# A change to a kernel

A Trainium2 kernel in raw Bass. Each change is traced through the code before it is run; then its result is given, and at the end why.

## The inputs

From the reference program:

~~~python
kernel_name = 'mk_audio_tower_d1_tok_audfeat1024_r4_6f4d16'
~~~

The reference program's inputs, by name, type and shape:

~~~text
x: float32 [8, 750, 256]
L0_tok_conv_w: float32 [256, 256, 2]
L0_tok_conv_b: float32 [256]
L0_tok_ln_gamma: float32 [256]
L0_tok_ln_beta: float32 [256]
L0_attn_Wq: float32 [1024, 256]
L0_attn_Wk: float32 [256, 256]
L0_attn_Wv: float32 [256, 256]
L0_attn_Wo: float32 [256, 1024]
L0_ffn_wg1: float32 [256, 64]
L0_ffn_bg1: float32 [64]
L0_ffn_wg2: float32 [64, 8]
L0_ffn_w_in: float32 [8, 256, 512]
L0_ffn_w_out: float32 [8, 512, 256]
~~~

## The kernel

This version passes the check below. Parts that the changes do not touch are left out, as marked.

~~~python
import concourse.bass as bass
from concourse import mybir
from contextlib import ExitStack
F32 = mybir.dt.float32
F32R = mybir.dt.float32r
I32 = mybir.dt.int32
U32 = mybir.dt.uint32
ALU = mybir.AluOpType
ACT = mybir.ActivationFunctionType
AX = mybir.AxisListType
BATCHES, FRAMES, DM = 8, 750, 256
SEQ = FRAMES // 2
P = 128
TT = -(-SEQ // P)
LAST = SEQ - (TT - 1) * P
QW = SEQ + SEQ % 2
TOK = BATCHES * SEQ
HEADS, KV, HD = 16, 4, 64
PAIRS = HEADS // 2
# ... lines 20 to 23 left out
EXPERTS, HID, TOPK, GATE = 8, 512, 2, 64
CAP = TOK + P
ROW = DM + 2
FT = (TOK * TOPK + EXPERTS * (P - 1)) // P
NOWHERE = EXPERTS * CAP
# ... lines 29 to 35 stand in the diff
assert REG == 2 * W1 and REG <= 512
LAG = 2
NP_ = 4
LATE_PAIRS = {1: PAIRS - 2, 4: PAIRS - 1}
LOWER, UPPER = slice(0, 64), slice(64, 128)
NR = 4
# ... lines 42 to 47 stand in the diff
WO = ["w0", "w1", "w2"]
XT = ["xt0", "xt1", "xt2"]
CV = ["cv0", "cv1", "cv2"]
X2T = ["x2t0", "x2t1"]
XNT = ["xnt0", "xnt1"]
RK = ["tri", "tot"]
def jobs_of(back, front, attention=True):
# ... lines 55 to 67 left out
class Turn:
    def __init__(self, b):
        self.b = b
        self.attention = not (isinstance(b, int) and b in (-1, BATCHES))
# ... lines 72 to 80 left out
            names, self.base = jobs_of(True, self.front), b * PER_TURN
        start = 0 if not isinstance(self.base, int) else self.base % 3
# ... lines 83 to 88 stand in the diff
    def upto(self, name):
        return self.base + (self.local[name] - FIRST_JOB + 1)
# ... lines 91 to 104 left out
def sent(b):
    return b * (16 * TOPK * TT)
class Link:
    def __init__(self, sem, engine):
        self.sem, self.engine, self.n = sem, engine, 0
# ... lines 110 to 113 left out
def build(nc, x, conv_w, conv_b, gamma, beta, wq, wk, wv, wo, wg1, bg1, wg2, w_in, w_out, xs, ys, rs_dram, out):
    ctx = ExitStack()
    with ctx:
        def sem(name):
            return ctx.enter_context(nc.semaphore(name))
        def sb(stack, name, shape, dt=F32):
            return stack.enter_context(nc.sbuf_tensor(name, shape, dt))
        keep = ctx
# ... lines 122 to 152 left out
        carry = sb(keep, "carry", [P, TT + 1, EXPERTS])
        carry0 = sb(keep, "carry0", [P, EXPERTS])
# ... lines 155 to 161 left out
        padi = sb(keep, "padi", [1, EXPERTS], I32)
        cntf = sb(keep, "cntf", [P, EXPERTS])
# ... lines 164 to 176 stand in the diff
        past = sb(keep, "past", [1, FT])
        rowh = sb(keep, "rowh", [1, FT])
        table = sb(keep, "table", [1, 2, FT], I32)
        pad_rows = sb(keep, "pad_rows", [P, ROW])
        tick_dve = sb(keep, "tick_dve", [1, 1])
# ... lines 182 to 187 stand in the diff
        gamma_b = sb(early, "gamma_b", [P, DM])
        beta_b = sb(early, "beta_b", [P, DM])
        xth = sb(early, "xth", [P, TT, 2 * DM], F32R)
# ... lines 191 to 196 stand in the diff
        rstd1 = sb(early, "rstd1", [P, TT])
# ... lines 198 to 231 stand in the diff
        act_h = sb(late, "act_h", [P, 2, HID])
# ... lines 233 to 240 stand in the diff
        S_BANK, O_BANK, G_BANK = 0, 3, 5
# ... lines 242 to 249 left out
        filled = sem("filled")
        drained = sem("drained")
# ... lines 252 to 256 left out
        pv_done = sem("pv_done")
# ... lines 258 to 262 left out
        normed = sem("normed")
# ... lines 264 to 267 left out
        h1_ready = sem("h1_ready")
# ... lines 269 to 277 left out
        scattered = sem("scattered")
        dve_link = sem("dve_link")
        pool_link = sem("pool_link")
        pad_ready = sem("pad_ready")
# ... lines 282 to 288 stand in the diff
        fx_filled = sem("fx_filled")
# ... lines 290 to 297 left out
        fy_done = sem("fy_done")
# ... lines 299 to 301 left out
        fin_ready = sem("fin_ready")
# ... lines 303 to 313 stand in the diff
        @block.sync
        def _(sp):
# ... lines 316 to 327 left out
            for i, w in enumerate((wk, wv)):
                at = ST_KV + i * 2 * KV * HD
# ... lines 330 to 347 left out
            def spread_recip(n, slot):
# ... lines 349 to 351 left out
                sp.wait_ge(rsums_out, (n + 1) * 16)
# ... lines 353 to 358 stand in the diff
                    if p == 0 and not (isinstance(b, int) and b == 0):
                        spread_recip(n - 1, (p - 1) % NR)
                    spread_sums(n, p % NR)
                    if p > 0:
# ... lines 363 to 405 stand in the diff
            for b in range(BATCHES):
# ... lines 407 to 409 left out
                sp.dma_start(fin_in[0:LAST, b, TT - 1, :],
                             ys[b * SEQ + (TT - 1) * P:(b + 1) * SEQ, :]).then_inc(fin_loaded[b], 16)
        @block.gpsimd
        def _(pool):
            g = nc.gpsimd
            link = Link(pool_link, pool)
            def tick(before):
                pool.wait_ge(ticked, before + 1)
                g.tensor_tensor(tick_pool[:, :], eps_c[0:1, 0:1], eps_c[0:1, 0:1], ALU.add).then_inc(ticked, 1)
# ... lines 419 to 473 left out
            def front_affine(b):
# ... lines 475 to 477 left out
                g.tensor_tensor(h_batch(b), xsum[:, :, :],
                                beta_b[:, :].unsqueeze(1).to_broadcast([P, TT, DM]),
                                ALU.add).then_inc(h1_ready, 1)
            def front(b):
# ... lines 482 to 491 stand in the diff
                            out=xs, out_offset=bass.IndirectOffsetOnAxis(ap=slot[:, t, k:k + 1], axis=0),
                            in_=payload[:, k, t, :], in_offset=None,
                            bounds_check=EXPERTS * CAP - 1, oob_is_err=False).then_inc(scattered, 16)
            def divide(n, p):
                slot = p % NR
                pool.wait_ge(recip_in[slot], recip_uses(n, p) * 32)
                for half in range(2):
                    rows = slice(64 * half, 64 * half + 64)
# ... lines 500 to 542 left out
            turn(Turn(BATCHES - 1))
# ... lines 544 to 561 stand in the diff
            F = ACT.Copy
            for src, dst in ((conv_b, bias2), (gamma, gamma_b), (beta, beta_b)):
                act.dma_start(dst[:, :], src.partition_broadcast(P)).then_inc(consts_in, 16)
# ... lines 565 to 592 left out
            def turn(tn):
# ... lines 594 to 606 left out
                for p in range(PAIRS):
# ... lines 608 to 627 left out
                    if p == 4 and tn.back:
                        copy_rows(b - 1)
                    if p == 5 and tn.back:
# ... lines 631 to 636 stand in the diff
            def gate(tn):
                act.wait_ge(filled, tn.upto("g"))
                s.activation(gate_t[:, :], general(tn, "g", TT * P)[0:GATE, :], ACT.Gelu,
                             bias=bg1_sb[:, 0:1]).then_inc(gate_ready, 1)
# ... lines 641 to 661 stand in the diff
            def gelu(n, u):
                act.wait_ge(fh_filled, n + 1)
                s.activation(act_h[:, u % 2, :], ps[:, 2 + u % 2, :], ACT.Gelu).then_inc(gelued, 1)
            def ft_high(n, u):
                for half, cols in enumerate(HALVES):
                    act.wait_ge(ft_filled, n * 2 + (half + 1))
                    s.activation(fhh[:, u % 2, cols], ps[:, 4 + half, 0:HID // 2], F).then_inc(ft_hi, 1)
# ... lines 669 to 674 stand in the diff
                    if more or u + 2 < UNROLL:
                        fx_high(j + 2, u + 2)
# ... lines 677 to 683 stand in the diff
                act.wait_ge(fin_ready, b + 1)
# ... lines 685 to 690 left out
        def _(dve):
            v = nc.vector
            link = Link(dve_link, dve)
            def tick():
                return v.memset(tick_dve[:, :], 0.0)
# ... lines 696 to 741 left out
            def residual(tn, b):
                for t in range(TT):
                    dve.wait_ge(filled, tn.upto(WO[t]))
                    v.tensor_tensor(h_tile(b, t), general(tn, WO[t], DM), h_tile(b, t), ALU.add
                                    ).then_inc(drained, 1)
                dve.wait_ge(drained, tn.upto(WO[TT - 1]))
                moments(lambda t: h_tile(b, t), mv3, 2, stats3)
            def back_xn(b):
# ... lines 750 to 757 stand in the diff
                dve.wait_ge(filled, tn.upto("l"))
                src = general(tn, "l", TT * EXPERTS).rearrange("p (t e) -> p t e", t=TT)
                link(v.tensor_reduce(mx[:, :, :], src, AX.X, ALU.max))
                v.tensor_tensor(shifted[:, :, :], src, mx[:, :, :].to_broadcast([P, TT, EXPERTS]),
                                ALU.subtract).then_inc(shift_ready, 1)
                dve.wait_ge(shift_ready, b + 1)
                tick().then_inc(drained, 2)
            def choose(b):
# ... lines 766 to 790 left out
            def slots(tn, b):
                dve.wait_ge(filled, tn.upto("tot"))
                tot = general(tn, "tot", TT * EXPERTS).rearrange("p (t e) -> p t e", t=TT)
                tri = general(tn, "tri", TT * EXPERTS).rearrange("p (t e) -> p t e", t=TT)
                for t in range(TT):
                    link(v.tensor_tensor(carry[:, t + 1, :], carry[:, t, :], tot[:, t, :], ALU.add))
                link(v.tensor_tensor(rank[:, :, :], carry[:, 0:TT, :], tri, ALU.add))
                tick().then_inc(drained, 2)
                v.tensor_tensor(pick0[:, :, :], hot0[:, :, :], rank[:, :, :], ALU.mult)
                v.tensor_copy(carry[:, 0, :], carry[:, TT, :])
                link(v.tensor_tensor(pick1[:, :, :], hot1[:, :, :], rank[:, :, :], ALU.mult))
                v.tensor_reduce(slotf[:, :, 0:1], pick0[:, :, :], AX.X, ALU.add)
                link(v.tensor_reduce(slotf[:, :, 1:2], pick1[:, :, :], AX.X, ALU.add))
                link(v.tensor_tensor(slotg[:, :, :], slotf[:, :, :], beyond[:, :, :], ALU.add))
                v.tensor_copy(slot[:, :, :], slotg[:, :, :]).then_inc(slots_ready, 1)
# ... lines 806 to 874 left out
            def turn(tn):
                b = tn.b
                qk_low(tn)
                for p in range(PAIRS):
# ... lines 879 to 897 left out
                        front_norm(b + 1)
# ... lines 899 to 904 stand in the diff
                        if tn.back:
# ... lines 906 to 908 left out
                    if p == 5 and tn.back:
                        shift(tn, b - 1)
                        choose(b - 1)
                    if p == 6 and tn.front:
# ... lines 913 to 975 stand in the diff
                                ALU.subtract).then_inc(fx_lo, 1)
            def ft_low(n, u):
                for half, cols in enumerate(HALVES):
                    dve.wait_ge(ft_hi, n * 2 + (half + 1))
                    v.tensor_tensor(fhl[:, u % 2, cols], ps[:, 4 + half, 0:HID // 2], fhh[:, u % 2, cols].bitcast(F32),
                                    ALU.subtract).then_inc(ft_lo, 1)
            def gated(n, u, reuse):
# ... lines 983 to 993 stand in the diff
                    gated(j, u, None if head and u < 3 else i * 32 + (16 * (u // 3)))
# ... lines 995 to 1001 stand in the diff
            dve.wait_ge(fin_clear, 1)
            for b in range(BATCHES):
# ... lines 1004 to 1006 left out
                v.tensor_tensor(o, o, h_batch(b), ALU.add).then_inc(fin_ready, 1)
        @block.tensor
        def _(pe):
# ... lines 1010 to 1015 stand in the diff
                    pe.wait_ge(drained, n - 2)
# ... lines 1017 to 1021 left out
            def transposes(tn):
                for t in range(TT):
                    claim(tn, XT[t])
                    dst = general(tn, XT[t])
# ... lines 1026 to 1081 left out
            def values(n, p):
                pe.wait_ge(masked, n + 1)
                buf = prob[:, p % NP_, :]
                for half in range(2):
# ... lines 1086 to 1088 left out
                    dst = ps[:, O_BANK + half, :]
# ... lines 1090 to 1093 left out
                    t_.matmul(dst[:, 2 * P:QW], vo[0:LAST, 2, g, :], r[0:LAST, W0:REG],
                              start=False, stop=True).then_inc(pv_done, 1)
            def output(tn, b):
                pe.wait_ge(normed, (b + 1) * PAIRS)
                for t in range(TT):
                    claim(tn, WO[t])
                    rows = P if t < TT - 1 else QW - t * P
                    for c in range(PAIRS):
# ... lines 1102 to 1110 stand in the diff
                        last = t_.transpose(dst[:, t * P:(t + 1) * P], payload[:, 0, t, c * P:(c + 1) * P],
                                            ident[:, :])
                    last.then_inc(filled, 1)
            def router_hidden(tn, b):
                claim(tn, "g")
                pe.wait_ge(drained, tn.upto(X2T[1]))
                for c in range(2):
                    last = t_.matmul(general(tn, "g", TT * P)[0:GATE, :], wg1_sb[:, c, :], x2t[:, c, :],
                                     start=(c == 0), stop=(c == 1))
                last.then_inc(filled, 1)
            def router_logits(tn, b):
                claim(tn, "l")
                pe.wait_ge(gate_ready, b + 1)
                for t in range(TT):
                    last = t_.matmul(general(tn, "l")[:, t * EXPERTS:(t + 1) * EXPERTS],
                                     gate_t[:, t * P:(t + 1) * P], wg2_sb[:, :], start=True, stop=True)
                last.then_inc(filled, 1)
            def counts(tn, b):
                pe.wait_ge(chosen_ready, b + 1)
                for name, m in (("tri", before_m), ("tot", ones_m)):
                    claim(tn, name)
                    t_.matmul(general(tn, name, TT * EXPERTS), m[:, :],
                              chosen[:, :, :].rearrange("p t e -> p (t e)"), start=True, stop=True
                              ).then_inc(filled, 1)
# ... lines 1135 to 1177 left out
            turns(pe.Fori, turn)
# ... lines 1179 to 1189 stand in the diff
                    pe.wait_ge(fx_lo, n - 1)
# ... lines 1191 to 1194 left out
            def up(n, u, e):
                pe.wait_ge(fx_lo, n + 1)
                if not isinstance(n, int) or n >= 2:
# ... lines 1198 to 1204 stand in the diff
                for half in range(2):
                    if not isinstance(n, int) or n >= 1:
                        pe.wait_ge(ft_lo, n * 2 + (half - 1))
                    for c in (2 * half, 2 * half + 1):
                        last = t_.transpose(ps[:, 4 + half, c % 2 * P:(c % 2 + 1) * P],
# ... lines 1210 to 1235 stand in the diff
                        up(j + 1, u + 1, after)
                    if more or u + 2 < UNROLL:
                        row_transposes(j + 2, u + 2, i if u + 2 < UNROLL else i + 1)
                    down(j, u, e)
                    e = after
            pe.wait_ge(table_ready, 1)
# ... lines 1242 to 1249 stand in the diff
def kernel(x, L0_tok_conv_w, L0_tok_conv_b, L0_tok_ln_gamma, L0_tok_ln_beta, L0_attn_Wq, L0_attn_Wk, L0_attn_Wv,
# ... lines 1251 to 1277 left out
    xs = nc.dram_tensor("expert_rows", (NOWHERE + P, ROW), F32).ap()
# ... lines 1279 to 1284 left out
~~~

## The check

Each version is built for the chip and then run in the instruction-level simulator with its race detector on. The run must end, and the outputs must be finite and agree with the reference within bounds. A version can fail by a data race, a semaphore race, a deadlock, NaN or inf, wrong values, a read of memory that it has not written, or a refusal by the build. The simulator fills memory that was never written with NaN and refuses most reads of bytes that still belong to an earlier tile.

## Change 1, to the kernel above

~~~diff
--- before.py
+++ after.py
@@ -29,7 +29,13 @@
 OFF = 1 << 20
 UNROLL = 6
 HALVES = (slice(0, HID // 2), slice(HID // 2, HID))
-EARLY_EXPERTS = 4
+LISTED = BATCHES - 2
+FIRST = 24
+REST = FT - FIRST
+EW = 4 * 2 * HID
+DURING = 4
+assert FIRST % UNROLL == 0 and FIRST > 2 * UNROLL
+assert P * FIRST + EXPERTS * (P - 1) <= LISTED * SEQ * TOPK
 assert FT % UNROLL == 0 and TT == 3 and SEQ <= WINDOW + P
 W0, W1, W2 = QW, QW - P, QW - 2 * P
 REG = W0 + W2
@@ -42,6 +48,9 @@
 SR = 8
 SW = QW // SR
 assert QW % SR == 0
+AT_TRANSPOSES, AT_HIDDEN, AT_LOGITS, AT_SLOTS = 2, 4, 5, 7
+SPLITS = [(e, half) for e in range(EXPERTS) for half in range(2)]
+SPLIT_FROM = 4
 EARLY_Q = 6
 QKV = ["k0", "k1"] + [f"q{j}" for j in range(EARLY_Q)] + ["v0", "v1", "v2"]
 LATE_QS = [f"q{j}" for j in range(EARLY_Q, PAIRS)]
@@ -83,6 +92,8 @@
         self.local = {name: k for k, name in enumerate(names)}
         self.bank_start = start
     def bank(self, name):
+        if not self.attention and self.b == BATCHES and name not in WO:
+            return 2
         return (self.bank_start + self.local[name]) % 3
     def before(self, name):
         return self.base + (self.local[name] - FIRST_JOB)
@@ -164,13 +175,15 @@
         cnti = sb(keep, "cnti", [P, EXPERTS], I32)
         cnts = sb(keep, "cnts", [P, EXPERTS], I32)
         tilesf = sb(keep, "tilesf", [P, EXPERTS])
+        starts = sb(keep, "starts", [P, EXPERTS])
+        done = sb(keep, "done", [P, EXPERTS])
+        onward = sb(keep, "onward", [P, EXPERTS])
         ends = sb(keep, "ends", [P, EXPERTS])
         lag_rows = sb(keep, "lag_rows", [P, EXPERTS])
         iota_j = sb(keep, "iota_j", [1, FT])
         tile_j = sb(keep, "tile_j", [1, FT])
         total1 = sb(keep, "total1", [1, 1])
         over = sb(keep, "over", [1, FT, EXPERTS])
-        overw = sb(keep, "overw", [1, FT, EXPERTS])
         expf = sb(keep, "expf", [1, FT])
         rowf = sb(keep, "rowf", [1, FT])
         rowg = sb(keep, "rowg", [1, FT])
@@ -182,6 +195,10 @@
         tick_pool = sb(keep, "tick_pool", [1, 1])
         eps_c = sb(keep, "eps_c", [P, TT])
         early = ExitStack()
+        qs = sb(early, "qs", [P, 2, PAIRS, QW], F32R)
+        kh = sb(early, "kh", [P, KV, TT * P], F32R)
+        kl = sb(early, "kl", [P, KV, TT * P], F32R)
+        scores_bytes = 4 * (2 * PAIRS * QW + 2 * KV * TT * P)
         x_sb = sb(early, "x_sb", [P, TT, 2 * DM])
         xsum = sb(early, "xsum", [P, TT, DM])
         bias2 = sb(early, "bias2", [P, DM])
@@ -191,6 +208,14 @@
         xtl = sb(early, "xtl", [P, TT, 2 * DM], F32R)
         y_sb = sb(early, "y_sb", [P, TT, DM])
         xn = y_sb
+        xnh = sb(early, "xnh", [P, 2, TT * P], F32R)
+        xnl = sb(early, "xnl", [P, 2, TT * P], F32R)
+        cwh = sb(early, "cwh", [P, 4, DM], F32R)
+        cwl = sb(early, "cwl", [P, 4, DM], F32R)
+        wqh = sb(early, "wqh", [P, 2, HEADS * HD], F32R)
+        wql = sb(early, "wql", [P, 2, HEADS * HD], F32R)
+        wkvh = sb(early, "wkvh", [P, 2, 2, KV * HD], F32R)
+        wkvl = sb(early, "wkvl", [P, 2, 2, KV * HD], F32R)
         stats = sb(early, "stats", [P, TT, 6])
         mv1 = sb(early, "mv1", [P, TT, 2])
         ve1 = sb(early, "ve1", [P, TT])
@@ -198,34 +223,21 @@
         mv2 = sb(early, "mv2", [P, TT, 2])
         ve2 = sb(early, "ve2", [P, TT])
         rstd2 = sb(early, "rstd2", [P, TT])
-        xnh = sb(early, "xnh", [P, 2, TT * P], F32R)
-        xnl = sb(early, "xnl", [P, 2, TT * P], F32R)
-        qs = sb(early, "qs", [P, 2, PAIRS, QW], F32R)
-        kh = sb(early, "kh", [P, KV, TT * P], F32R)
-        kl = sb(early, "kl", [P, KV, TT * P], F32R)
+        prob = sb(early, "prob", [P, NP_, 3 * REG])
         vo = sb(early, "vo", [P, TT, KV, P])
-        prob = sb(early, "prob", [P, NP_, 3 * REG])
+        causal = sb(early, "causal", [P, P])
+        win_causal = sb(early, "win_causal", [P, 2 * W2])
+        before_ring = (TT * 2 * DM + TT * DM + 3 * DM + 2 * TT * 2 * DM + TT * DM + 4 * TT * P + 8 * DM
+                       + 4 * HEADS * HD + 8 * KV * HD + NP_ * 3 * REG + TT * KV * P + P + 2 * W2 + TT * 14)
+        sb(early, "before_ring", [P, max(6 * EW - before_ring, 1)])
         ring = sb(early, "ring", [P, NR, 2, QW])
         sums = sb(early, "sums", [2 * SR, NR, SW])
         rsums = sb(early, "rsums", [2 * SR, NR, SW])
         recip = sb(early, "recip", [P, NR, QW])
         ot = sb(early, "ot", [P, PAIRS, QW])
-        cwh = sb(early, "cwh", [P, 4, DM], F32R)
-        cwl = sb(early, "cwl", [P, 4, DM], F32R)
-        wqh = sb(early, "wqh", [P, 2, HEADS * HD], F32R)
-        wql = sb(early, "wql", [P, 2, HEADS * HD], F32R)
-        wkvh = sb(early, "wkvh", [P, 2, 2, KV * HD], F32R)
-        wkvl = sb(early, "wkvl", [P, 2, 2, KV * HD], F32R)
         wo_sb = sb(early, "wo_sb", [P, PAIRS, DM])
-        causal = sb(early, "causal", [P, P])
-        win_causal = sb(early, "win_causal", [P, 2 * W2])
         early.close()
         late = ExitStack()
-        wih = sb(late, "wih", [P, EXPERTS * 2 * HID], F32R)
-        wil = sb(late, "wil", [P, EXPERTS * 2 * HID], F32R)
-        woh = sb(late, "woh", [P, EXPERTS * 4 * DM], F32R)
-        wol = sb(late, "wol", [P, EXPERTS * 4 * DM], F32R)
-        raw = sb(late, "raw", [P, 2, 2, 2 * HID])
         xt_rows = sb(late, "xt_rows", [P, UNROLL, ROW])
         fxh = sb(late, "fxh", [P, 2, 2 * P], F32R)
         fxl = sb(late, "fxl", [P, 2, 2 * P], F32R)
@@ -233,8 +245,13 @@
         fhh = sb(late, "fhh", [P, 2, HID], F32R)
         fhl = sb(late, "fhl", [P, 2, HID], F32R)
         y_rows = sb(late, "y_rows", [P, 3, DM])
+        work_bytes = 4 * (UNROLL * ROW + 4 * 2 * P + 6 * HID + 3 * DM)
+        assert work_bytes <= scores_bytes
+        sb(late, "behind_work", [P, (scores_bytes - work_bytes) // 4])
+        ew = sb(late, "ew", [P, EXPERTS * EW], F32R)
         late.close()
         final = ExitStack()
+        sb(final, "before_sums", [P, scores_bytes // 4])
         fin_in = sb(final, "fin_in", [P, BATCHES, TT, 2 * DM])
         final.close()
         ps = ctx.enter_context(nc.psum_tensor("ps", [P, 8, 512], F32))
@@ -282,7 +299,7 @@
         ticked = sem("ticked")
         pad_done = sem("pad_done")
         table_ready = sem("table_ready")
-        raw_in = [[sem(f"raw_in{i}{half}") for half in range(2)] for i in range(2)]
+        raw_in = [[sem(f"raw_in{e}_{half}") for half in range(2)] for e in range(EXPERTS)]
         exp_hi = sem("exp_hi")
         exp_lo = sem("exp_lo")
         rows_in = [sem(f"rows_in{i}") for i in range(UNROLL)]
@@ -303,11 +320,14 @@
         fin_stored = sem("fin_stored")
         block = ctx.enter_context(nc.Block())
         def general(turn, name, width=512):
-            return ps[:, G_BANK + turn.bank(name), 0:width]
+            at = 256 if not turn.attention and name == RK[1] else 0
+            return ps[:, G_BANK + turn.bank(name), at:min(at + width, 512)]
         def h_tile(b, t):
             return h_all[:, bass.ds((b * TT + t) * DM, DM)]
         def h_batch(b):
             return h_all[:, bass.ds(b * (TT * DM), TT * DM)].rearrange("p (t d) -> p t d", t=TT)
+        def weight(e, half, low):
+            return ew[:, e * EW + (2 * half + low) * 2 * HID:e * EW + (2 * half + low + 1) * 2 * HID]
         stage = prob[:, :, :].rearrange("p n c -> p (n c)")
         ST_CONV, ST_Q = 0, 4 * DM
         ST_KV = ST_Q + 2 * HEADS * HD
@@ -353,6 +373,13 @@
                 for half in range(2):
                     sp.dma_start(recip[64 * half:64 * half + 64, slot, :],
                                  rs_dram[slot, half, :].partition_broadcast(64)).then_inc(recip_in[slot], 16)
+            def load_expert(e, half):
+                if e == 0 and half == 0:
+                    sp.wait_ge(filled, Turn(BATCHES - 1).upto(LATE_QS[-1]))
+                    sp.wait_ge(h1_ready, BATCHES)
+                sp.dma_start(weight(e, half, 1).bitcast(F32).rearrange("p (c o) -> p c o", c=2 + 2 * half),
+                             (w_in, w_out)[half][e, :, :].rearrange("(c p) o -> p c o", p=P)
+                             ).then_inc(raw_in[e][half], 16)
             def turn_loads(b, load):
                 for p in range(PAIRS):
                     n = b * PAIRS + p
@@ -363,43 +390,43 @@
                         spread_recip(n - 1, (p - 1) % NR)
                     if p == 1 and load:
                         load()
+                    if isinstance(b, int) and b == BATCHES - 1:
+                        load_expert(*SPLITS[p])
             turn_loads(0, lambda: next_x(2))
             with sp.Fori(3, BATCHES) as loaded:
                 turn_loads(loaded - 2, lambda: next_x(loaded))
             turn_loads(BATCHES - 2, None)
             turn_loads(BATCHES - 1, None)
             spread_recip(BATCHES * PAIRS - 1, (PAIRS - 1) % NR)
-            last = Turn(BATCHES)
-            sp.wait_ge(filled, last.upto("w2"))
-            sp.wait_ge(drained, last.upto("w2"))
-            def load_expert(e):
-                for half, w in enumerate((w_in, w_out)):
-                    if e >= 2:
-                        sp.wait_ge(exp_lo, 2 * (e - 2) + half + 1)
-                    c = 2 if half == 0 else 4
-                    sp.dma_start(raw[:, e % 2, half, :].rearrange("p (c o) -> p c o", c=c),
-                                 w[e, :, :].rearrange("(c p) o -> p c o", p=P)).then_inc(raw_in[e % 2][half], 16)
-            for e in range(EARLY_EXPERTS):
-                load_expert(e)
-            sp.wait_ge(pad_ready, 1)
-            for e in range(EXPERTS):
-                row = sp.value_load(padi[0:1, e:e + 1], min_val=0, max_val=NOWHERE - P)
-                sp.dma_start(xs[bass.ds(row, P), :], pad_rows[:, :]).then_inc(pad_done, 16)
-            sp.wait_ge(table_ready, 1)
-            sp.wait_ge(pad_done, 16 * (EXPERTS + 1))
-            sp.wait_ge(scattered, sent(BATCHES))
             def load_rows(j, u, reuse):
                 row = sp.value_load(table[0:1, 1, bass.ds(j, 1)], min_val=0, max_val=NOWHERE)
                 if reuse is not None:
                     sp.wait_ge(y_out[u % 3], reuse)
                 sp.dma_start(xt_rows[:, u, :], xs[bass.ds(row, P), :]).then_inc(rows_in[u], 16)
+            def load_six(i):
+                for u in range(UNROLL):
+                    load_rows(i * UNROLL + u, u, i * 32 - 16 + 16 * (u // 3))
+            sp.wait_ge(pv_done, 2 * BATCHES * PAIRS)
+            for e, half in ((4, 0), (4, 1), (5, 0), (5, 1)):
+                load_expert(e, half)
+            sp.wait_ge(table_ready, 1)
+            sp.wait_ge(scattered, sent(LISTED))
             for u in range(UNROLL):
                 load_rows(u, u, None)
-            for e in range(EARLY_EXPERTS, EXPERTS):
-                load_expert(e)
-            with sp.Fori(1, FT // UNROLL) as i:
-                for u in range(UNROLL):
-                    load_rows(i * UNROLL + u, u, i * 32 - 16 + 16 * (u // 3))
+            sp.wait_ge(filled, Turn(BATCHES).upto("w2"))
+            for e, half in ((6, 0), (6, 1), (7, 0), (7, 1)):
+                load_expert(e, half)
+            with sp.Fori(1, FIRST // UNROLL) as i:
+                load_six(i)
+            sp.wait_ge(pad_ready, 1)
+            for e in range(EXPERTS):
+                row = sp.value_load(padi[0:1, e:e + 1], min_val=0, max_val=NOWHERE - P)
+                sp.dma_start(xs[bass.ds(row, P), :], pad_rows[:, :]).then_inc(pad_done, 16)
+            sp.wait_ge(table_ready, 2)
+            sp.wait_ge(pad_done, 16 * (EXPERTS + 1))
+            sp.wait_ge(scattered, sent(BATCHES))
+            with sp.Fori(FIRST // UNROLL, FT // UNROLL) as i:
+                load_six(i)
             sp.wait_ge(fin_clear, 1)
             for u in range(3):
                 sp.wait_ge(y_out[u], 16 * (FT // 3))
@@ -482,10 +509,10 @@
                 rstd(0, mv1, ve1, rstd1, b + 1)
                 front_affine(b)
                 rstd(1, mv2, ve2, rstd2, b + 1)
-            def dispatch(b):
+            def dispatch(b, tiles=0):
                 pool.wait_ge(slots_ready, b + 1)
                 pool.wait_ge(copy_ready, b + 1)
-                tick(b)
+                tick(b + tiles)
                 for t in range(TT):
                     for k in range(TOPK):
                         g.indirect_dma_start(
@@ -544,18 +571,22 @@
             late_divides(BATCHES - 1, lambda: None)
             dispatch(BATCHES - 2)
             rstd(2, mv3, ve3, rstd3, BATCHES)
-            dispatch(BATCHES - 1)
-            def scatter(j_done, u, fresh):
+            def scatter(j_done, u):
                 pool.wait_ge(fy_done, j_done)
-                tick(j_done + (BATCHES - 1))
+                last_dispatched = not isinstance(j_done, int) or j_done > AT_SLOTS + 1
+                tick(j_done + (BATCHES - 1 if last_dispatched else BATCHES - 2))
                 g.indirect_dma_start(
                     out=ys.rearrange("t (k d) -> (t k) d", k=TOPK),
                     out_offset=bass.IndirectOffsetOnAxis(ap=xt_rows[:, u, DM:DM + 1].bitcast(I32), axis=0),
                     in_=y_rows[:, u % 3, :], in_offset=None,
                     bounds_check=TOPK * TOK - 1, oob_is_err=False).then_inc(y_out[u % 3], 16)
-            with pool.Fori(0, FT // UNROLL) as i:
+            for j in range(2 * UNROLL):
+                if j == AT_SLOTS + 1:
+                    dispatch(BATCHES - 1, AT_SLOTS + 1)
+                scatter(j + 1, j % UNROLL)
+            with pool.Fori(2, FT // UNROLL) as i:
                 for u in range(UNROLL):
-                    scatter(i * UNROLL + (u + 1), u, False)
+                    scatter(i * UNROLL + (u + 1), u)
         @block.scalar
         def _(act):
             s = nc.scalar
@@ -631,6 +662,8 @@
                         router_exp(b - 1)
                     if p == 6 and tn.front:
                         xnt_hi(tn)
+                    if isinstance(b, int) and b == BATCHES - 1 and p >= SPLIT_FROM:
+                        expert_hi(*SPLITS[p - SPLIT_FROM])
             def copy_rows(b):
                 act.wait_ge(xn2_ready, b + 1)
                 s.activation(payload[:, 1, :, 0:DM], payload[:, 0, :, 0:DM], F).then_inc(copy_ready, 1)
@@ -641,21 +674,22 @@
             def router_exp(b):
                 act.wait_ge(shift_ready, b + 1)
                 s.activation(expd[:, :, :], shifted[:, :, :], ACT.Exp).then_inc(expd_ready, 1)
+            def expert_hi(e, half):
+                act.wait_ge(raw_in[e][half], 16)
+                s.activation(weight(e, half, 0), weight(e, half, 1).bitcast(F32), F).then_inc(exp_hi, 1)
             turns(act.Fori, turn)
-            def expert_hi(e):
-                for half, dst in enumerate((wih, woh)):
-                    act.wait_ge(raw_in[e % 2][half], 16 * (e // 2 + 1))
-                    s.activation(dst[:, e * 1024:(e + 1) * 1024], raw[:, e % 2, half, :], F).then_inc(exp_hi, 1)
             last = Turn(BATCHES)
             for pair in (PAIRS - 2, PAIRS - 1):
                 raise_a((BATCHES - 1) * PAIRS + pair, pair)
-            expert_hi(0)
-            copy_rows(BATCHES - 1)
-            expert_hi(1)
-            gate(last)
-            router_exp(BATCHES - 1)
-            for e in range(2, EXPERTS):
-                expert_hi(e)
+            for e, half in SPLITS[PAIRS - SPLIT_FROM:]:
+                expert_hi(e, half)
+            def beside(j):
+                if j == AT_TRANSPOSES:
+                    copy_rows(BATCHES - 1)
+                if j == AT_HIDDEN:
+                    gate(last)
+                if j == AT_LOGITS + 1:
+                    router_exp(BATCHES - 1)
             def fx_high(n, u):
                 act.wait_ge(fx_filled, n + 1)
                 s.activation(fxh[:, u % 2, :], ps[:, u % 2, 0:2 * P], F).then_inc(fx_hi, 1)
@@ -669,6 +703,8 @@
             def six(base, more):
                 for u in range(UNROLL):
                     j = base + u
+                    if isinstance(j, int):
+                        beside(j)
                     ft_high(j, u)
                     if more or u + 1 < UNROLL:
                         gelu(j + 1, u + 1)
@@ -677,7 +713,9 @@
             fx_high(0, 0)
             fx_high(1, 1)
             gelu(0, 0)
-            with act.Fori(0, FT // UNROLL - 1) as i:
+            six(0, True)
+            six(UNROLL, True)
+            with act.Fori(2, FT // UNROLL - 1) as i:
                 six(i * UNROLL, True)
             six(FT - UNROLL, False)
             for b in range(BATCHES):
@@ -750,8 +788,8 @@
                 if not isinstance(b, int) or b > 0:
                     dve.wait_ge(scattered, sent(b))
                 norm(lambda t: payload[:, 0, t, 0:DM], lambda t: h_tile(b, t), mv3, rstd3, 2, b + 1, xn2_ready)
-            def x2t_copy(tn):
-                for c in range(2):
+            def x2t_copy(tn, parts=(0, 1)):
+                for c in parts:
                     dve.wait_ge(filled, tn.upto(X2T[c]))
                     v.tensor_copy(x2t[:, c, :], general(tn, X2T[c], TT * P)).then_inc(drained, 1)
             def shift(tn, b):
@@ -899,6 +937,8 @@
                     if p == 2:
                         if tn.front:
                             front_moments(b + 1)
+                        if isinstance(b, int) and b == BATCHES - 1:
+                            first_table()
                         if tn.back:
                             residual(tn, b - 1)
                     if p == 3:
@@ -913,63 +953,102 @@
                         xnt_lo(tn, hi_count(b, PAIRS + 5))
                     if p > LAG:
                         invert(n - LAG - 1, p - LAG - 1)
-            def expert_lo(e):
-                for half, (dst, high) in enumerate(((wil, wih), (wol, woh))):
-                    dve.wait_ge(exp_hi, 2 * e + half + 1)
-                    v.tensor_tensor(dst[:, e * 1024:(e + 1) * 1024], raw[:, e % 2, half, :],
-                                    high[:, e * 1024:(e + 1) * 1024].bitcast(F32), ALU.subtract
-                                    ).then_inc(exp_lo, 1)
+                    if isinstance(b, int) and b == BATCHES - 1 and p >= SPLIT_FROM:
+                        expert_lo(*SPLITS[p - SPLIT_FROM])
+            def expert_lo(e, half):
+                dve.wait_ge(exp_hi, 2 * e + half + 1)
+                v.tensor_tensor(weight(e, half, 1), weight(e, half, 1).bitcast(F32),
+                                weight(e, half, 0).bitcast(F32), ALU.subtract).then_inc(exp_lo, 1)
+            def prefix(tiles):
+                link(v.tensor_copy(ends[:, 0:1], tiles[:, 0:1]))
+                for e in range(1, EXPERTS):
+                    link(v.tensor_tensor(ends[:, e:e + 1], ends[:, e - 1:e], tiles[:, e:e + 1], ALU.add))
+            def whole_tiles(extra):
+                link(v.tensor_tensor(cntf[:, :], carry[:, 0, :], carry0[:, :], ALU.subtract))
+                link(v.tensor_scalar(cntf[:, :], cntf[:, :], float(extra), None, ALU.add))
+                link(v.tensor_copy(cnti[:, :], cntf[:, :]))
+                link(v.tensor_scalar(cnts[:, :], cnti[:, :], 7, None, ALU.logical_shift_right))
+                link(v.tensor_copy(tilesf[:, :], cnts[:, :]))
+                link(v.tensor_scalar(lag_rows[:, :], tilesf[:, :], float(-P), float(CAP), ALU.mult, ALU.add))
+            def rows_of_tiles(n):
+                link(v.tensor_tensor(over[:, 0:n, :], ends[0:1, :].unsqueeze(1).to_broadcast([1, n, EXPERTS]),
+                                     tile_j[:, 0:n].unsqueeze(2).to_broadcast([1, n, EXPERTS]), ALU.is_le))
+                link(v.tensor_reduce(expf[:, 0:n], over[:, 0:n, :], AX.X, ALU.add))
+                link(v.tensor_tensor(over[:, 0:n, :], over[:, 0:n, :],
+                                     lag_rows[0:1, :].unsqueeze(1).to_broadcast([1, n, EXPERTS]), ALU.mult))
+                link(v.tensor_reduce(rowf[:, 0:n], over[:, 0:n, :], AX.X, ALU.add))
+                link(v.scalar_tensor_tensor(rowg[:, 0:n], tile_j[:, 0:n], float(P), rowf[:, 0:n],
+                                            ALU.mult, ALU.add))
+            def first_table():
+                whole_tiles(0)
+                prefix(tilesf)
+                link(v.tensor_copy(tile_j[:, :], iota_j[:, :]))
+                rows_of_tiles(FIRST)
+                v.tensor_copy(table[:, 0, 0:FIRST], expf[:, 0:FIRST])
+                link(v.tensor_tensor(starts[:, :], ends[:, :], tilesf[:, :], ALU.subtract))
+                v.tensor_scalar(starts[:, :], starts[:, :], float(FIRST), None, ALU.min)
+                link(v.tensor_scalar(ends[:, :], ends[:, :], float(FIRST), None, ALU.min))
+                link(v.tensor_tensor(done[:, :], ends[:, :], starts[:, :], ALU.subtract))
+                v.memset(onward[:, :], 0.0)
+                link(v.tensor_copy(table[:, 1, 0:FIRST], rowg[:, 0:FIRST]))
+                v.tensor_tensor(onward[:, 0:EXPERTS - 1], done[:, 1:EXPERTS], done[:, 0:EXPERTS - 1], ALU.subtract
+                                ).then_inc(table_ready, 1)
+                dve.wait_ge(table_ready, 1)
+            def second_table_lists():
+                v.tensor_copy(padi[:, :], carry[0:1, 0, :]).then_inc(pad_ready, 1)
+                whole_tiles(P - 1)
+                link(v.tensor_tensor(tilesf[:, :], tilesf[:, :], done[:, :], ALU.subtract))
+                v.scalar_tensor_tensor(lag_rows[:, :], done[:, :], float(P), lag_rows[:, :], ALU.mult, ALU.add)
+                prefix(tilesf)
+                link(v.scalar_tensor_tensor(lag_rows[:, :], onward[:, :], float(P), lag_rows[:, :],
+                                            ALU.mult, ALU.add))
+                link(v.tensor_scalar(total1[:, :], ends[0:1, EXPERTS - 1:EXPERTS], -1.0, None, ALU.add))
+            def second_table():
+                v.tensor_scalar(past[:, 0:REST], iota_j[:, 0:REST], total1[:, 0:1], None, ALU.is_gt)
+                link(v.tensor_scalar(tile_j[:, 0:REST], iota_j[:, 0:REST], total1[:, 0:1], None, ALU.min))
+                rows_of_tiles(REST)
+                v.tensor_copy(table[:, 0, FIRST:FT], expf[:, 0:REST])
+                link(v.tensor_scalar(rowf[:, 0:1], done[0:1, 0:1], float(P), None, ALU.mult))
+                link(v.tensor_scalar(rowg[:, 0:REST], rowg[:, 0:REST], rowf[:, 0:1], None, ALU.add))
+                link(v.scalar_tensor_tensor(rowh[:, 0:REST], past[:, 0:REST], float(NOWHERE), rowg[:, 0:REST],
+                                            ALU.mult, ALU.add))
+                link(v.tensor_scalar(rowh[:, 0:REST], rowh[:, 0:REST], float(NOWHERE), None, ALU.min))
+                v.tensor_copy(table[:, 1, FIRST:FT], rowh[:, 0:REST]).then_inc(table_ready, 1)
             turn(Turn(0))
+            before = link.n
             turn(Turn(1))
             start = link.n
+            assert start - before == LINKS, (start, before, LINKS)
             with dve.Fori(2, BATCHES - 1) as b:
                 link.n = (b - 2) * LINKS + start
                 turn(Turn(b))
             link.n = start + LINKS * (BATCHES - 3)
-            before_last = link.n
             turn(Turn(BATCHES - 1))
-            assert link.n - before_last == LINKS - 2, (link.n, before_last, LINKS)
             last_turn = Turn(BATCHES)
             last_pair = BATCHES * PAIRS - 1
             raise_b(last_pair - 1, PAIRS - 2)
             raise_b(last_pair, PAIRS - 1)
             for back in (2, 1, 0):
                 invert(last_pair - back, PAIRS - 1 - back)
+            for e, half in SPLITS[PAIRS - SPLIT_FROM:-4]:
+                expert_lo(e, half)
             residual(last_turn, BATCHES - 1)
             back_xn(BATCHES - 1)
-            expert_lo(0)
-            x2t_copy(last_turn)
-            expert_lo(1)
-            shift(last_turn, BATCHES - 1)
-            choose(BATCHES - 1)
-            slots(last_turn, BATCHES - 1)
-            v.tensor_tensor(cntf[:, :], carry[:, 0, :], carry0[:, :], ALU.subtract)
-            v.tensor_copy(padi[:, :], carry[0:1, 0, :]).then_inc(pad_ready, 1)
-            dve.wait_ge(pad_ready, 1)
-            link(v.tensor_scalar(cntf[:, :], cntf[:, :], float(P - 1), None, ALU.add))
-            link(v.tensor_copy(cnti[:, :], cntf[:, :]))
-            link(v.tensor_scalar(cnts[:, :], cnti[:, :], 7, None, ALU.logical_shift_right))
-            link(v.tensor_copy(tilesf[:, :], cnts[:, :]))
-            v.tensor_scalar(lag_rows[:, :], tilesf[:, :], float(-P), float(CAP), ALU.mult, ALU.add)
-            link(v.tensor_copy(ends[:, 0:1], tilesf[:, 0:1]))
-            for e in range(1, EXPERTS):
-                link(v.tensor_tensor(ends[:, e:e + 1], ends[:, e - 1:e], tilesf[:, e:e + 1], ALU.add))
-            link(v.tensor_scalar(total1[:, :], ends[0:1, EXPERTS - 1:EXPERTS], -1.0, None, ALU.add))
-            v.tensor_scalar(past[:, :], iota_j[:, :], total1[:, 0:1], None, ALU.is_gt)
-            link(v.tensor_scalar(tile_j[:, :], iota_j[:, :], total1[:, 0:1], None, ALU.min))
-            link(v.tensor_tensor(over[:, :, :], ends[0:1, :].unsqueeze(1).to_broadcast([1, FT, EXPERTS]),
-                                 tile_j[:, :].unsqueeze(2).to_broadcast([1, FT, EXPERTS]), ALU.is_le))
-            v.tensor_reduce(expf[:, :], over[:, :, :], AX.X, ALU.add)
-            link(v.tensor_tensor(overw[:, :, :], over[:, :, :],
-                                 lag_rows[0:1, :].unsqueeze(1).to_broadcast([1, FT, EXPERTS]), ALU.mult))
-            link(v.tensor_reduce(rowf[:, :], overw[:, :, :], AX.X, ALU.add))
-            link(v.scalar_tensor_tensor(rowg[:, :], tile_j[:, :], float(P), rowf[:, :], ALU.mult, ALU.add))
-            v.tensor_copy(table[:, 0, :], expf[:, :])
-            link(v.scalar_tensor_tensor(rowh[:, :], past[:, :], float(NOWHERE), rowg[:, :], ALU.mult, ALU.add))
-            link(v.tensor_scalar(rowh[:, :], rowh[:, :], float(NOWHERE), None, ALU.min))
-            v.tensor_copy(table[:, 1, :], rowh[:, :]).then_inc(table_ready, 1)
-            for e in range(2, EXPERTS):
-                expert_lo(e)
+            for e, half in SPLITS[-4:]:
+                expert_lo(e, half)
+            def beside(j):
+                if j in (AT_TRANSPOSES + 1, AT_TRANSPOSES + 2):
+                    x2t_copy(last_turn, (j - AT_TRANSPOSES - 1,))
+                if j == AT_LOGITS:
+                    shift(last_turn, BATCHES - 1)
+                if j == AT_LOGITS + 1:
+                    choose(BATCHES - 1)
+                if j == AT_SLOTS:
+                    slots(last_turn, BATCHES - 1)
+                if j == AT_SLOTS + 1:
+                    second_table_lists()
+                if j == AT_SLOTS + 2:
+                    second_table()
             def fx_low(n, u):
                 dve.wait_ge(fx_hi, n + 1)
                 v.tensor_tensor(fxl[:, u % 2, :], ps[:, u % 2, 0:2 * P], fxh[:, u % 2, :].bitcast(F32),
@@ -983,11 +1062,13 @@
                 if reuse is not None:
                     dve.wait_ge(y_out[u % 3], reuse)
                 dve.wait_ge(fy_filled, n + 1)
-                v.tensor_scalar(y_rows[:, u % 3, :], ps[:, 6 + u % 2, 0:DM], xt_rows[:, u % UNROLL, DM + 1:ROW],
+                v.tensor_scalar(y_rows[:, u % 3, :], ps[:, 6, 0:DM], xt_rows[:, u % UNROLL, DM + 1:ROW],
                                 None, ALU.mult).then_inc(fy_done, 1)
             def six(i, base, head, more):
                 for u in range(UNROLL):
                     j = base + u
+                    if isinstance(j, int):
+                        beside(j)
                     ft_low(j, u)
                     if more or u + 2 < UNROLL:
                         fx_low(j + 2, u + 2)
@@ -995,7 +1076,8 @@
             fx_low(0, 0)
             fx_low(1, 1)
             six(0, 0, True, True)
-            with dve.Fori(1, FT // UNROLL - 1) as i:
+            six(1, UNROLL, False, True)
+            with dve.Fori(2, FT // UNROLL - 1) as i:
                 six(i, i * UNROLL, False, True)
             six(FT // UNROLL - 1, FT - UNROLL, False, False)
             v.memset(fin_in[:, :, TT - 1, :], 0.0).then_inc(fin_clear, 1)
@@ -1010,6 +1092,10 @@
             t_ = nc.tensor
             def claim(tn, name):
                 n = tn.before(name)
+                if isinstance(n, int) and not tn.attention and tn.b == BATCHES and name not in WO:
+                    if name not in ("l", "tot"):
+                        pe.wait_ge(drained, n)
+                    return
                 if not isinstance(n, int):
                     pe.wait_ge(drained, n - 2)
                 elif n >= 3:
@@ -1102,9 +1188,21 @@
                         last = t_.matmul(general(tn, WO[t], DM)[0:rows, :], ot[:, c, t * P:t * P + rows],
                                          wo_sb[:, c, :], start=(c == 0), stop=(c == PAIRS - 1))
                     last.then_inc(filled, 1)
-            def x2_transposes(tn, b):
+            def last_output(tn):
+                for pairs in ((0, 1, 2, 3), (4, 5), (6, 7)):
+                    pe.wait_ge(normed, (BATCHES - 1) * PAIRS + (pairs[-1] + 1))
+                    for t in range(TT):
+                        if pairs[0] == 0:
+                            claim(tn, WO[t])
+                        rows = P if t < TT - 1 else QW - t * P
+                        for c in pairs:
+                            last = t_.matmul(general(tn, WO[t], DM)[0:rows, :], ot[:, c, t * P:t * P + rows],
+                                             wo_sb[:, c, :], start=(c == 0), stop=(c == PAIRS - 1))
+                        if pairs[-1] == PAIRS - 1:
+                            last.then_inc(filled, 1)
+            def x2_transposes(tn, b, parts=(0, 1)):
                 pe.wait_ge(xn2_ready, b + 1)
-                for c in range(2):
+                for c in parts:
                     claim(tn, X2T[c])
                     dst = general(tn, X2T[c], TT * P)
                     for t in range(TT):
@@ -1179,11 +1277,7 @@
             last_turn = Turn(BATCHES)
             for pair in (PAIRS - 2, PAIRS - 1):
                 values((BATCHES - 1) * PAIRS + pair, pair)
-            output(last_turn, BATCHES - 1)
-            x2_transposes(last_turn, BATCHES - 1)
-            router_hidden(last_turn, BATCHES - 1)
-            router_logits(last_turn, BATCHES - 1)
-            counts(last_turn, BATCHES - 1)
+            last_output(last_turn)
             def row_transposes(n, u, i):
                 pe.wait_ge(rows_in[u % UNROLL], (i + 1) * 16)
                 if not isinstance(n, int) or n >= 2:
@@ -1198,7 +1292,7 @@
                     pe.wait_ge(gelued, n - 1)
                 three(ps[:, 2 + u % 2, :],
                       [(fxh[:, u % 2, c * P:(c + 1) * P], fxl[:, u % 2, c * P:(c + 1) * P],
-                        wih[:, bass.ds(e * 1024 + c * HID, HID)], wil[:, bass.ds(e * 1024 + c * HID, HID)])
+                        ew[:, bass.ds(e * EW + c * HID, HID)], ew[:, bass.ds(e * EW + (2 + c) * HID, HID)])
                        for c in range(2)]).then_inc(fh_filled, 1)
             def h_transposes(n, u):
                 pe.wait_ge(gelued, n + 1)
@@ -1210,26 +1304,38 @@
                                             act_h[:, u % 2, c * P:(c + 1) * P], ident[:, :])
                     last.then_inc(ft_filled, 1)
             def down(n, u, e):
-                if not isinstance(n, int) or n >= 2:
-                    pe.wait_ge(fy_done, n - 1)
-                dst = ps[:, 6 + u % 2, 0:DM]
+                if not isinstance(n, int) or n >= 1:
+                    pe.wait_ge(fy_done, n)
+                dst = ps[:, 6, 0:DM]
                 for half in range(2):
                     pe.wait_ge(ft_lo, n * 2 + (half + 1))
                     for c in (2 * half, 2 * half + 1):
                         cols = slice(c * P, (c + 1) * P)
-                        at = bass.ds(e * 1024 + c * DM, DM)
-                        t_.matmul(dst, fhh[:, u % 2, cols], woh[:, at], start=(c == 0), stop=False)
-                        t_.matmul(dst, fhh[:, u % 2, cols], wol[:, at], start=False, stop=False)
-                        last = t_.matmul(dst, fhl[:, u % 2, cols], woh[:, at], start=False, stop=(c == 3))
+                        high = ew[:, bass.ds(e * EW + 4 * HID + c * DM, DM)]
+                        low = ew[:, bass.ds(e * EW + 6 * HID + c * DM, DM)]
+                        t_.matmul(dst, fhh[:, u % 2, cols], high, start=(c == 0), stop=False)
+                        t_.matmul(dst, fhh[:, u % 2, cols], low, start=False, stop=False)
+                        last = t_.matmul(dst, fhl[:, u % 2, cols], high, start=False, stop=(c == 3))
                 last.then_inc(fy_filled, 1)
             def expert_of(j):
                 e = pe.value_load(table[0:1, 0, bass.ds(j, 1)], min_val=0, max_val=EXPERTS - 1)
                 pe.wait_ge(exp_lo, e * 2 + 2)
                 return e
+            def beside(j):
+                if j in (AT_TRANSPOSES, AT_TRANSPOSES + 1):
+                    x2_transposes(last_turn, BATCHES - 1, (j - AT_TRANSPOSES,))
+                if j == AT_HIDDEN:
+                    router_hidden(last_turn, BATCHES - 1)
+                if j == AT_LOGITS:
+                    router_logits(last_turn, BATCHES - 1)
+                if j == AT_SLOTS:
+                    counts(last_turn, BATCHES - 1)
             def six(i, base, more):
                 e = expert_of(base)
                 for u in range(UNROLL):
                     j = base + u
+                    if isinstance(j, int):
+                        beside(j)
                     h_transposes(j, u)
                     if more or u + 1 < UNROLL:
                         after = expert_of(j + 1)
@@ -1242,8 +1348,11 @@
             row_transposes(0, 0, 0)
             row_transposes(1, 1, 0)
             up(0, 0, expert_of(0))
+            pe.wait_ge(drained, last_turn.upto("w2"))
             six(0, 0, True)
-            with pe.Fori(1, FT // UNROLL - 1) as i:
+            six(1, UNROLL, True)
+            pe.wait_ge(table_ready, 2)
+            with pe.Fori(2, FT // UNROLL - 1) as i:
                 six(i, i * UNROLL, True)
             six(FT // UNROLL - 1, FT - UNROLL, False)
 LINKS = 19
~~~

### Trace

1. The hunks, in order.
- Constants: EARLY_EXPERTS goes. LISTED=6, FIRST=24, REST=30, EW=4096, the AT_ steps and SPLITS come in.
- Turn.bank: non-WO jobs of Turn(8) go to PSUM bank 5+2=7.
- Keep buffers: starts, done and onward in, overw out.
- Early and late SBUF: reordered, a single `ew`, fin_in behind a spacer.
- raw_in: 16 semaphores. general(): "tot" at column 256.
- SP: expert loads inside turn 7, rows in two phases.
- Pool: dispatch(7) between scatters 7 and 8.
- ACT and DVE: splits inside turn 7, two tables, `beside` work.
- PE: last_output, `beside`, down in bank 6 only.

2. Constants. SEQ=375, QW=376, TOK=3000, FT=(6000+1016)//128=54. 24%6=0 and 24>12. 128·24+1016=4088 ≤ 4500. REG=376+120=496. Every assert holds.

3. SBUF map, in floats per partition behind the scores region of 9088. The `before_ring` sum is 24538, and 6·EW=24576, so the spacer is 38 and ring starts about where expert 6 starts. Expert 0 covers x_sb to part of xth; 1 reaches into xnl; 2 and 3 cover cwh to part of wkvl; 4 and 5 cover prob, vo and the masks; 6 and 7 cover ring to ot and part of wo_sb. Work is 6412 floats, at most 9088, and behind_work is 2676, so `ew` begins behind the scores. Early grows by 152 bytes, keep gains 96 and loses 1728, and late shrinks from 173104 to 167424 bytes. Space is no concern.

4. Are experts 0 to 3 loaded over live data? `load_expert(0, 0)` waits for `filled` up to q7 of turn 7 and `h1_ready` 8. The first means every earlier PE read (xth, xtl, cwh, xnh, wkvh, wqh) is finished, since matmuls complete in program order, as the Trainium skill's TensorE page states. The second covers Pool's last read of xsum and beta_b. Later loads follow on the same sequencer. No live byte is touched.

5. Can that wait close a cycle? SP stands at p=0, having issued spread_recip for pair 55 and spread_sums for pair 56. Held back are the sums of pair 57 and the reciprocal of 56. Pair 57's sums are needed by invert at the end of DVE's p=4. Pair 56's reciprocal is needed by a Pool divide, which cannot stand in front of rstd for xn2, because back_xn precedes that invert already in the old order. Ring slot 0 is rewritten only for pair 60, about p=6. LATE_PAIRS puts q7 at PE p=4, and its claim asks only `drained >= n-2`. The exact job order is left out; the printed lines show no cycle. ACT's expert_hi at p=4..7 needs SP's p=0..3, which need inverts of DVE p=3..5; these come earlier.

6. Experts 4 and 5 wait `pv_done` 128: two increments per pair over 64 pairs. Prob, vo and the masks are then spent, and so are qs and kh, under xt_rows and fxh. Experts 6 and 7 wait `filled` up to w2 of Turn(8), behind `normed` 64, so ring, recip, ot and wo_sb are spent. Each ACT write of a high part follows its own raw_in 16; DVE's in-place low follows exp_hi 2e+half+1. Order is 4, then 8, then 4 splits on both engines. PE indices `(2+c)*HID`, `4*HID` and `6*HID` match weight().

7. First table. At p=2 of turn 7 carry holds batches 0..5, since slots(6) comes later in that turn. Whole tiles number at least (4500-1016)/128, above 27, so 24 exist. SP waits `scattered >= sent(6)`=576. Can dispatch(6) increments fill that count? back_xn(6) on DVE waits for 576 before the payload is rewritten, and dispatch(6) waits for copy_ready 7, so no.

8. Loads of rows 0..23 run beside dispatch(6) and dispatch(7), which scatter into xs. Is it a DRAM race? Listed tiles contain only ranks below the six-batch count, and new ranks are above it; pad rows start at the final count. The bytes are disjoint. A detector that took the whole of xs as written would object; nothing printed settles this.

9. Second table. Row = P·j + sum of lag over earlier experts + P·done[0], with lag = CAP - P·rest + P·(done[e+1]-done[e]). This telescopes to e·CAP + P·(done[e] + j - end[e-1]), which is right. Past tiles clamp to NOWHERE=25024, exact in fp32. Unlinked writes (lag_rows, past, starts) are each followed by a linked instruction before their reader. Writes to table columns 24..53 meet only reads of columns below 24 before `table_ready` 2.

10. Link counts. The loop sets `(b - 2) * LINKS + start`; the new assert compares one full turn with 19, which the loop already relied on. Turn 7 may add links because nothing afterwards uses a symbolic count.

11. Pool ticks. Dispatches 0..6 give 7. Scatter j_done=1 passes 7, and j_done=8 passes 14. dispatch(7, 8) passes 15, j_done=9 passes 16. All agree.

12. PSUM. Bank 7: x2t0 claims after w2 is drained; x2t1 after x2t0 is copied; g after x2t1; l waits for gate_ready; tri waits for the shift ticks; tot follows tri in PE order, at columns 256..279. The tot start clears bits, not tri's data. DVE reads both after `filled` for tot. Bank 5 is first used in six(0), after drained w2. Bank 6 is guarded by `fy_done, n`. Bank 3 is free since normed 64 implies the raises. last_output interleaves groups in three distinct banks.

13. Beside steps. PE 3 needs DVE 3, which needs PE's down(2). PE 4 needs DVE 4 (x2t1). ACT 4 needs g; PE 5 needs gate; DVE 5, ACT 6, DVE 6, PE 7 and DVE 7 follow. Pool's dispatch at 8 needs slots_ready from DVE 7, and gated(8) needs from Pool only y_out of tile 5. Row 13 needs the scatter of tile 7, before dispatch(7). No cycle.

14. Reuse values: load_six(1) waits 16,16,16,32,32,32; i=4 waits 112 and 128, tiles 18..23. six(1) gated waits 32 then 48. These fit. fin_in lies over experts 0 to 2 and is cleared after the last gated. Semaphores grow by twelve.

15. Weighing: no failure follows. The riskiest access is the early read of xs beside later scatters, closed by `sp.wait_ge(scattered, sent(LISTED))` with whole tiles only. Next is the wait for q7, whose job order is partly hidden. The forecast is a pass.

Verdict before the run: it passes the check (chance of passing: 80 in 100).

### Result

The version passed the check.

## Why change 1 passed

A near version deadlocked:

~~~text
DeadlockException: Deadlock detected!
simulate(): machine quiescent with 32 timeline(s) still parked — deadlock:
  core 0 I-1309: parked on SemWait { wait: SyncWait { sync_type: semaphore, id: 189, ant_name: Some("fy_done"), wait_mode: sem_ge_imm, wait_value: Some(3), wait_reg: None }, receive_overhead_ns: 8 }
  core 0 I-2096: parked on SemWait { wait: SyncWait { sync_type: semaphore, id: 185, ant_name: Some("ft_filled"), wait_mode: sem_ge_imm, wait_value: Some(5), wait_reg: None }, receive_overhead_ns: 8 }
[cut]
~~~

From that version to this one:

~~~diff
--- before.py
+++ after.py
@@ -49,5 +49,5 @@
 SW = QW // SR
 assert QW % SR == 0
-AT_TRANSPOSES, AT_HIDDEN, AT_LOGITS, AT_SLOTS = 2, 3, 4, 6
+AT_TRANSPOSES, AT_HIDDEN, AT_LOGITS, AT_SLOTS = 2, 4, 5, 7
 SPLITS = [(e, half) for e in range(EXPERTS) for half in range(2)]
 SPLIT_FROM = 4
@@ -789,6 +789,6 @@
                     dve.wait_ge(scattered, sent(b))
                 norm(lambda t: payload[:, 0, t, 0:DM], lambda t: h_tile(b, t), mv3, rstd3, 2, b + 1, xn2_ready)
-            def x2t_copy(tn):
-                for c in range(2):
+            def x2t_copy(tn, parts=(0, 1)):
+                for c in parts:
                     dve.wait_ge(filled, tn.upto(X2T[c]))
                     v.tensor_copy(x2t[:, c, :], general(tn, X2T[c], TT * P)).then_inc(drained, 1)
@@ -1038,6 +1038,6 @@
                 expert_lo(e, half)
             def beside(j):
-                if j == AT_HIDDEN:
-                    x2t_copy(last_turn)
+                if j in (AT_TRANSPOSES + 1, AT_TRANSPOSES + 2):
+                    x2t_copy(last_turn, (j - AT_TRANSPOSES - 1,))
                 if j == AT_LOGITS:
                     shift(last_turn, BATCHES - 1)
@@ -1201,7 +1201,7 @@
                         if pairs[-1] == PAIRS - 1:
                             last.then_inc(filled, 1)
-            def x2_transposes(tn, b):
+            def x2_transposes(tn, b, parts=(0, 1)):
                 pe.wait_ge(xn2_ready, b + 1)
-                for c in range(2):
+                for c in parts:
                     claim(tn, X2T[c])
                     dst = general(tn, X2T[c], TT * P)
@@ -1323,6 +1323,6 @@
                 return e
             def beside(j):
-                if j == AT_TRANSPOSES:
-                    x2_transposes(last_turn, BATCHES - 1)
+                if j in (AT_TRANSPOSES, AT_TRANSPOSES + 1):
+                    x2_transposes(last_turn, BATCHES - 1, (j - AT_TRANSPOSES,))
                 if j == AT_HIDDEN:
                     router_hidden(last_turn, BATCHES - 1)
~~~

The easiest place to break is bank 7, which now carries every router job of the last turn, between expert tiles; only `tri` and `tot` lie in it together, at different columns. For all of them but `l` and `tot`, `claim` waits `pe.wait_ge(drained, n)`, so PE may transpose `x2t1` only after DVE has copied `x2t0`.

The near version put both transposes in PE's `beside(2)`, while DVE's `x2t_copy(last_turn)` stood in `beside(3)`. DVE reaches that only after `ft_low(2)` and `gated(2)`. Those need PE's `h_transposes(2)` and `down(2)`, which PE issues after the claim that is blocked. This closes the cycle. The message fits: `ft_filled` 5 equals 2·2+1, likely ACT in `ft_high(2)`; `fy_done` 3 is likely Pool's scatter of tile 2. The printed part shows neither PE's nor DVE's own wait.

Here `x2_transposes(last_turn, BATCHES - 1, (j - AT_TRANSPOSES,))` splits the pair. PE 2 makes `x2t0` and finishes tile 2, DVE 3 copies it, and PE 3 makes `x2t1`. DVE 4 copies that, and `AT_HIDDEN` 4 lets `router_hidden` wait for it when `down(3)` is already issued. The rule comes from the code: a wait inside `beside(j)` on PE may need DVE's `beside(j)`, never its `beside(j + 1)`.

On a chip. No chip run of this version is shown, and a pass in the simulator leaves that open.

The trace in hindsight. The forecast was right. Step 13 decided it, with step 12's claim order: "PE 3 needs DVE 3, which needs PE's down(2)" is the link that the near version lacked.

Step 6 is false at "Order is 4, then 8, then 4 splits on both engines": ACT runs 4 in turn 7, then 12 in a row from `SPLITS[PAIRS - SPLIT_FROM:]`; only DVE runs 4, 8, 4. The order of the indices is the same, so nothing follows from it. Step 6 also puts `kh` "under xt_rows and fxh": both of those lie over `qs` alone, and `kh` starts at float 6016, under the end of `y_rows`. Both buffers are spent by then, so this changes nothing either.

Step 5 rested on left-out job order; "LATE_PAIRS puts q7 at PE p=4" is false: PE projects `q7` at p=1, and LATE_PAIRS only places the previous turn's last two pairs among the early queries. The pass settles step 5's cycle doubt and step 8's detector doubt in the simulator only.

To carry over. When jobs that share one PSUM bank are placed between the steps of a software pipeline, check for each claim that the copy freeing the bank stands, on the other engine, before any step that needs work the claiming engine issues later. Two jobs in one slot need that copy within the same slot if the second one's claim waits for it.
